# A change to a kernel

A Trainium2 kernel in Tile for eight cores. Each change is traced through the code before it is run; then its result is given, and at the end why.

## The inputs

From the reference program:

~~~python
kernel_name = 'mk_seq_preln_d1_jaxref_r8_90a8a0'
~~~

The reference program's inputs, by name, type and shape, before any split over the cores:

~~~text
L0_attn_hidden_states: bfloat16 [4, 512, 512]
L0_attn_Wq: bfloat16 [4096, 512]
L0_attn_Wk: bfloat16 [1024, 512]
L0_attn_Wv: bfloat16 [1024, 512]
L0_attn_Wo: bfloat16 [512, 4096]
L0_attn_Wg: bfloat16 [4096, 512]
L0_attn_Win: bfloat16 [32, 512]
L0_attn_dt_bias: bfloat16 [32]
L0_attn_A_log_bias: bfloat16 [32]
L0_attn_gnorm_w: bfloat16 [128]
L0_ffn_W: bfloat16 [512, 512]
L0_ffn_b: bfloat16 [512]
L0_ffn_Wq: bfloat16 [256, 512]
L0_ffn_Wk: bfloat16 [256, 512]
L0_ffn_A: bfloat16 [8, 16, 512]
L0_ffn_Bm: bfloat16 [8, 512, 16]
~~~

## The kernel

This version passes the check below.

~~~python
import numpy as np
import concourse.bass as bass
from concourse import mybir
from contextlib import ExitStack
F32 = mybir.dt.float32
BF = mybir.dt.bfloat16
FH = mybir.dt.float16
AF = mybir.ActivationFunctionType
OP = mybir.AluOpType
AX = mybir.AxisListType
GROUPS = [list(range(8))]
RANK = ("core_a", "core_b", "hbm")
NLE = "natural_log_exp_and_others"
def input_shard_spec():
    return {
        "L0_attn_hidden_states": (None, RANK, None),
        "L0_attn_Wq": (RANK, None),
        "L0_attn_Wk": (RANK, None),
        "L0_attn_Wv": (RANK, None),
        "L0_attn_Wg": (RANK, None),
        "L0_attn_Wo": (None, RANK),
        "L0_attn_Win": (RANK, None),
        "L0_attn_dt_bias": (RANK,),
        "L0_attn_A_log_bias": (RANK,),
        "L0_ffn_W": (RANK, None),
        "L0_ffn_Wq": (RANK, None),
        "L0_ffn_Wk": (RANK, None),
        "L0_ffn_A": (RANK, None, None),
        "L0_ffn_Bm": (RANK, None, None),
    }
def _bf16(a):
    import ml_dtypes
    return np.ascontiguousarray(a).astype(ml_dtypes.bfloat16)
def _tables():
    l = np.arange(512, dtype=np.float32)
    inv = (1.0 / 10000.0 ** (np.arange(0, 128, 2, dtype=np.float32) / 128)).astype(np.float32)
    ang = (inv[:, None] * l[None, :]).astype(np.float32)
    cos = np.concatenate([np.cos(ang), np.cos(ang)], 0)
    sin = np.concatenate([-np.sin(ang), np.sin(ang)], 0)
    rope = np.stack([cos, sin], 1).astype(np.float16)
    eye = np.eye(128, dtype=np.float32)
    one = np.ones((128, 128), np.float32)
    tri = np.triu(one)
    low = np.tril(one, -1)
    f32 = np.stack([eye, tri, low, one, -tri], 1)
    sel = np.tile(np.eye(16, 240, 112, dtype=np.float32), (8, 1))
    bft = _bf16(np.concatenate([eye, one / 128, sel], 1))
    k = np.arange(64)
    j = np.arange(128)
    dl = np.ones((80, 256), np.float16)
    dl[:64, :128] = np.minimum(j, 64)[None, :] == k[:, None] + 1
    dl[:64, 128:] = j[None, :] - 64 == k[:, None]
    dr = np.zeros((80, 4, 128), np.float16)
    dr[:64, :, :64] = np.where(k[:, None] + 1 > k[None, :], -60000.0, 0.0)[:, None, :]
    dr[:64, :, 64:] = np.where(k[:, None] > k[None, :], -60000.0, 0.0)[:, None, :]
    for s in range(2):
        for h in range(4):
            dr[72 + s * 4 + h, h] = 1.0
    dtab = np.concatenate([dl, dr.reshape(80, 512)], 1)
    return rope, f32, bft, eye.astype(np.float16), dtab
def kernel(tc, ins, outs):
    nc = tc.nc
    ins = {k: v[tuple(slice(None) for _ in v.shape)] for k, v in ins.items()}
    E_ = mybir.EngineType
    with tc.manual_schedule(engines={E_.PE, E_.Activation, E_.DVE, E_.SP, E_.Pool}):
        _body(tc, nc, ins, outs[0])
def _body(tc, nc, ins, out):
    x = ins["L0_attn_hidden_states"]
    rope_np, f32_np, bft_np, eyeh_np, dt_np = _tables()
    rope_d = nc.inline_tensor(rope_np, name="ropetab")
    f_d = nc.inline_tensor(f32_np, name="f32tab")
    b_d = nc.inline_tensor(bft_np, name="bftab")
    h_d = nc.inline_tensor(eyeh_np, name="eyeh")
    d_d = nc.inline_tensor(dt_np, name="decaytab")
    def act(o, i, f, **kw):
        return nc.scalar.activation(out=o, in_=i, func=f, **kw)
    tt = nc.vector.tensor_tensor
    mm = nc.tensor.matmul
    NG = dict(skip_group_check=True)
    with ExitStack() as es:
        const = es.enter_context(tc.sbuf_pool(name="const", bufs=1))
        big = es.enter_context(tc.sbuf_pool(name="big", bufs=1))
        work = es.enter_context(tc.sbuf_pool(name="work", bufs=2))
        dram = es.enter_context(tc.tile_pool(name="dram", bufs=1, space=bass.MemoryType.DRAM))
        ps = es.enter_context(tc.psum_pool(name="ps", bufs=1))
        BANKS = {"A": 3, "py": 2, "pm": 3}
        def psum(tag, shape, dt=F32, name="pt"):
            return ps.tile(shape, dt, name=name, tag=tag, bufs=BANKS[tag])
        esA = ExitStack()
        pa = esA.enter_context(tc.sbuf_pool(name="phaseA", bufs=1))
        nc.scalar.preload_act_table_set(NLE)
        xo = [big.tile([128, 512], BF, name=f"xo{p}") for p in range(2)]
        for p in range(2):
            nc.sync.dma_start(out=xo[p][:], in_=x[2 * p : 2 * p + 2].rearrange("b q c -> (b q) c"))
        eyeh = const.tile([128, 128], FH, name="eyeh")
        nc.scalar.dma_start(out=eyeh[:], in_=h_d[:])
        ct = const.tile([128, 496], BF, name="ct")
        nc.sync.dma_start(out=ct[:], in_=b_d[:])
        ident = ct[:, 0:128]
        ones_m = ct[:, 128:256]
        wraw = big.tile([128, 16, 512], BF, name="wraw", tag="E")
        wq, wg, wkv = wraw[:, 0:4, :], wraw[:, 4:8, :], wraw[:, 12:14, :]
        win = pa.tile([4, 512], BF, name="win")
        nc.sync.dma_start(out=wkv[:, 0, :], in_=ins["L0_attn_Wk"])
        nc.sync.dma_start(out=wkv[:, 1, :], in_=ins["L0_attn_Wv"])
        nc.sync.dma_start(out=win[:], in_=ins["L0_attn_Win"])
        nc.sync.dma_start(out=wq, in_=ins["L0_attn_Wq"].rearrange("(t p) c -> p t c", p=128))
        cs = const.tile([128, 2, 512], FH, name="cs")
        nc.sync.dma_start(out=cs[:], in_=rope_d[:])
        sm = const.tile([128, 8], BF, name="sm")
        nc.gpsimd.dma_start(out=sm[:, 0:4], in_=ins["L0_attn_dt_bias"].unsqueeze(0).to_broadcast([128, 4]))
        nc.gpsimd.dma_start(out=sm[:, 4:8], in_=ins["L0_attn_A_log_bias"].unsqueeze(0).to_broadcast([128, 4]))
        gnb = const.tile([128, 1], BF, name="gnb")
        nc.gpsimd.dma_start(out=gnb[:], in_=ins["L0_attn_gnorm_w"].unsqueeze(1))
        ft = const.tile([128, 5, 128], F32, name="ft")
        LW = pa.tile([80, 16, 256], FH, name="LW")
        BD = pa.tile([80, 16, 512], FH, name="BD")
        fa = pa.tile([16, 512], BF, name="fa")
        fb = pa.tile([128, 4, 16], BF, name="fb")
        bias = const.tile([128, 512], BF, name="bias")
        def late_loads():
            q = nc.gpsimd
            wraw2 = pa.tile([128, 8, 512], BF, name="wraw2", tag="xv")
            wo, fl = wraw2[:, 0:4, :], wraw2[:, 4, :]
            q.dma_start(out=wo, in_=ins["L0_attn_Wo"].rearrange("(t p) c -> p t c", p=128))
            q.dma_start(out=fl[0:64], in_=ins["L0_ffn_W"])
            q.dma_start(out=fl[64:96], in_=ins["L0_ffn_Wq"])
            q.dma_start(out=fl[96:128], in_=ins["L0_ffn_Wk"])
            q.dma_start(out=fa[:], in_=ins["L0_ffn_A"].rearrange("e r c -> (e r) c"))
            q.dma_start(out=fb[:], in_=ins["L0_ffn_Bm"].rearrange("e (t p) r -> p (e t) r", p=128))
            q.dma_start(out=bias[:], in_=ins["L0_ffn_b"].unsqueeze(0).to_broadcast([128, 512]))
            return wo, fl
        eps = const.tile([128, 1], F32, name="eps")
        nc.vector.memset(eps[:], 1e-5)
        one1 = const.tile([128, 1], F32, name="one1")
        nc.vector.memset(one1[:], 1.0)
        def ln_stats(src, n=128):
            st = work.tile([n, 6], F32, name="st")
            mv = work.tile([n, 2], F32, name="mv")
            nc.vector.bn_stats(out=st[:], in_=src)
            nc.vector.bn_aggr(out=mv[:], in_=st[:])
            lv = work.tile([n, 1], F32, name="lv")
            act(lv[:], mv[:, 1:2], AF.Ln, bias=eps[0:n, 0:1])
            rs = work.tile([n, 1], F32, name="rs")
            act(rs[:], lv[:], AF.Exp, scale=-0.5)
            return mv, rs
        def ln_apply(src, dst, mv, rs):
            nc.vector.tensor_scalar(
                out=dst, in0=src, scalar1=mv[:, 0:1], scalar2=rs[:, 0:1], op0=OP.subtract, op1=OP.mult
            )
        xb = [big.tile([128, 8, 256], FH, name=f"xb{b}") for b in range(4)]
        lns = [ln_stats(xo[p][:]) for p in range(2)]
        snds = []
        def send_prep(p):
            xn = work.tile([128, 512], FH, name="xn")
            ln_apply(xo[p][:], xn[:], *lns[p])
            pt = psum("A", [128, 4, 128], FH, name="pxt")
            for kt in range(4):
                nc.tensor.transpose(out=pt[:, kt, :], in_=xn[:, kt * 128 : kt * 128 + 128], identity=eyeh[:])
            for b2 in range(2):
                snd = work.tile([128, 4, 64], FH, name="snd", bufs=4)
                nc.vector.tensor_copy(out=snd[:], in_=pt[:, :, 64 * b2 : 64 * b2 + 64])
                snds.append(snd)
        def bcasts(items):
            with tc.collective(
                replica_groups=GROUPS, shared_outs=[d for d, _, _ in items], sems=len(items)
            ) as cc:
                incs = [
                    cc.remote_dma_broadcast_einops(d, s_, remote_sem=sem, repeat=pat)
                    for (d, s_, pat), sem in zip(items, cc.sems)
                ]
                for (d, _, _), sem, inc in zip(items, cc.sems, incs):
                    cc.wait_inc(sem, inc, acquire=[d])
        send_prep(0)
        send_prep(1)
        bcasts([(xb[b][:], snds[b][:].rearrange("p k q -> p (k q)"), "R p f -> S p R f") for b in range(4)])
        nc.gpsimd.dma_start(out=ft[:], in_=f_d[:])
        nc.gpsimd.dma_start(out=LW[:], in_=d_d[:, 0:256].unsqueeze(1).to_broadcast([80, 16, 256]))
        nc.gpsimd.dma_start(out=BD[:], in_=d_d[:, 256:768].unsqueeze(1).to_broadcast([80, 16, 512]))
        nc.gpsimd.dma_start(out=wg, in_=ins["L0_attn_Wg"].rearrange("(t p) c -> p t c", p=128))
        def xT(b, kt):
            return xb[b][:, :, kt * 64 : kt * 64 + 64]
        wqT = big.tile([128, 4, 512], BF, name="wqT")
        wgT = big.tile([128, 4, 512], BF, name="wgT")
        wkT = big.tile([128, 4, 128], BF, name="wkT")
        wvT = big.tile([128, 4, 132], BF, name="wvT")
        woT = big.tile([128, 4, 512], BF, name="woT")
        gnw = const.tile([128, 1], F32, name="gnw")
        mhalf = const.tile([128, 4], F32, name="mhalf")
        nc.vector.memset(mhalf[:], -0.5)
        def tr4(srcs, n=128, rows=128):
            p = psum("A", [n, 4, rows], BF, name="pw")
            for j, s in enumerate(srcs):
                nc.tensor.transpose(out=p[:, j, :], in_=s, identity=ct[0:rows, 0:rows])
            return p
        def kts(s):
            return [s[:, kt * 128 : kt * 128 + 128] for kt in range(4)]
        nc.vector.tensor_copy(out=wkT[:], in_=tr4(kts(wkv[:, 0, :]))[:])
        nc.vector.tensor_copy(out=wvT[:, :, 0:128], in_=tr4(kts(wkv[:, 1, :]))[:])
        nc.vector.tensor_copy(out=wvT[:, :, 128:132], in_=tr4(kts(win[:]), rows=4)[:])
        def wq_tr(kt):
            p = tr4([wq[:, t, kt * 128 : kt * 128 + 128] for t in range(4)])
            d = wqT[:, kt, :].rearrange("p (a b) -> p a b", a=4)
            if kt % 2:
                nc.vector.tensor_copy(out=d, in_=p[:])
            else:
                nc.scalar.copy(out=d, in_=p[:])
        nc.vector.tensor_copy(out=gnw[:], in_=gnb[:])
        def wg_tr(kt):
            p = tr4([wg[:, t, kt * 128 : kt * 128 + 128] for t in range(4)])
            nc.scalar.copy(out=wgT[:, kt, :].rearrange("p (a b) -> p a b", a=4), in_=p[:])
        def wo_tr(h):
            p = tr4([wo[:, t, h * 128 : h * 128 + 128] for t in range(4)])
            act(woT[:, h, :].rearrange("p (a b) -> p a b", a=4), p[:], AF.Copy, scale=gnw[:, 0:1])
        fs = pa.tile([128, 4, 144], BF, name="fs")
        fbs = pa.tile([16, 512], BF, name="fbs")
        fwT = big.tile([128, 8, 576], BF, name="fwT")
        bmT = big.tile([128, 512], BF, name="bmT")
        def ffn_tr():
            nc.scalar.copy(out=fs[:, :, 0:128], in_=tr4(kts(fl))[:])
            nc.scalar.copy(out=fs[:, :, 128:144], in_=tr4(kts(fa[:]), rows=16)[:])
            nc.scalar.copy(
                out=fbs[:], in_=tr4([fb[:, t, :] for t in range(4)], n=16)[:].rearrange("p a b -> p (a b)")
            )
        qT = big.tile([128, 4, 4, 512], FH, name="qT")
        kT = big.tile([128, 4, 512], FH, name="kT")
        vsb = big.tile([128, 16, 128], BF, name="vsb")
        ktok = big.tile([128, 16, 128], FH, name="ktok")
        dz = const.tile([128, 16, 4], F32, name="dz")
        def mm4(p, lts, b):
            for kt in range(4):
                mm(p, lhsT=lts(kt), rhs=xT(b, kt), start=kt == 0, stop=kt == 3)
        def swap(raw, n):
            swp = pa.tile([128, 4, 512], FH, name="swp", bufs=2)
            nc.sync.dma_start(out=swp[0:64, 0:n], in_=raw[64:128, 0:n])
            nc.sync.dma_start(out=swp[64:128, 0:n], in_=raw[0:64, 0:n])
            return swp
        def rope(dst, raw, swp, n):
            tt(out=dst, in0=raw[:, 0:n], in1=cs[:, 0:1, :].to_broadcast([128, n, 512]), op=OP.mult)
            yield
            tt(out=swp[:, 0:n], in0=swp[:, 0:n], in1=cs[:, 1:2, :].to_broadcast([128, n, 512]), op=OP.mult)
            tt(out=dst, in0=dst, in1=swp[:, 0:n], op=OP.add)
            yield
        def k_proj(b, raw):
            p = psum("A", [128, 512], name="pk")
            mm4(p[:], lambda kt: wkT[:, kt, :], b)
            nc.scalar.copy(out=raw[:, b % 2, :], in_=p[:])
        def v_proj(b, xvf):
            for t2 in range(2):
                p = psum("A", [128, 2, 132], name="pv")
                for u in range(2):
                    t = 2 * t2 + u
                    for kt in range(4):
                        mm(
                            p[:, u, :], lhsT=xvf[:, kt, 128 * t : 128 * t + 128], rhs=wvT[:, kt, :],
                            start=kt == 0, stop=kt == 3,
                        )
                c = 4 * b + 2 * t2
                nc.vector.tensor_copy(out=dz[:, c : c + 2, :], in_=p[:, :, 128:132])
                nc.scalar.copy(out=vsb[:, c : c + 2, :], in_=p[:, :, 0:128])
        def k_tok(b):
            p = psum("A", [128, 4, 128], FH, name="pkt")
            for t in range(4):
                nc.tensor.transpose(out=p[:, t, :], in_=kT[:, b, t * 128 : t * 128 + 128], identity=eyeh[:])
            nc.vector.tensor_copy(out=ktok[:, 4 * b : 4 * b + 4, :], in_=p[:])
        ea = const.tile([128, 4], F32, name="ea")
        act(ea[:], sm[:, 4:8], AF.Exp)
        kropes = []
        for pr in range(2):
            raw = pa.tile([128, 4, 512], FH, name="raw", bufs=2)
            xvw = pa.tile([128, 2, 4, 512], FH, name="xv")
            for b in (2 * pr, 2 * pr + 1):
                nc.vector.tensor_copy(
                    out=xvw[:, b % 2].rearrange("p k (r q) -> p k r q", q=64),
                    in_=xb[b][:].rearrange("p r (k q) -> p k r q", q=64),
                )
                k_proj(b, raw)
                v_proj(b, xvw[:, b % 2])
                wq_tr(b)
            swp = swap(raw, 2)
            r = rope(kT[:, 2 * pr : 2 * pr + 2, :], raw, swp, 2)
            next(r)
            kropes.append(r)
        raws = {}
        def q_proj(b, hs):
            if b not in raws:
                raws[b] = pa.tile([128, 4, 512], FH, name="raw", bufs=2)
            for h in hs:
                p = psum("A", [128, 512], name="pq")
                mm4(p[:], lambda kt: wqT[:, kt, h * 128 : h * 128 + 128], b)
                nc.scalar.copy(out=raws[b][:, h, :], in_=p[:])
        gsd = dram.tile([2, 16, 4, 3, 128], FH, name="gsd")
        egd = dram.tile([16, 4, 128], FH, name="egd")
        eG = big.tile([128, 16, 512], FH, name="eG", tag="eG")
        wdec = const.tile([128, 16, 4], F32, name="wdec")
        dec = const.tile([128, 16, 4], F32, name="dec")
        def c64(name):
            return pa.tile([128, 16, 4], F32, name=name)
        def decays():
            z = c64("z")
            tt(out=z[:], in0=dz[:], in1=sm[:, 0:4].unsqueeze(1).to_broadcast([128, 16, 4]), op=OP.add)
            az = c64("az")
            nc.vector.scalar_tensor_tensor(out=az[:], in0=z[:], scalar=-1.0, in1=z[:], op0=OP.mult, op1=OP.min)
            ez = c64("ez")
            act(ez[:], az[:], AF.Exp)
            lz = c64("lz")
            act(lz[:], ez[:], AF.Ln, bias=one1[:, 0:1])
            yield
            dt = c64("dt")
            nc.vector.scalar_tensor_tensor(out=dt[:], in0=z[:], scalar=0.0, in1=lz[:], op0=OP.max, op1=OP.add)
            dtc = c64("dtc")
            nc.vector.tensor_scalar_max(out=dtc[:], in0=dt[:], scalar1=1e-19)
            l3 = pa.tile([128, 2, 64], F32, name="l3")
            act(l3[:], dtc[:].rearrange("p a b -> p (a b)").unsqueeze(1).to_broadcast([128, 2, 64]), AF.Ln)
            g = c64("g")
            nc.vector.scalar_tensor_tensor(
                out=g[:], in0=dt[:], scalar=-1.0, in1=ea[:].unsqueeze(1).to_broadcast([128, 16, 4]),
                op0=OP.mult, op1=OP.mult,
            )
            g3 = pa.tile([128, 2, 64], F32, name="g3")
            nc.vector.tensor_scalar_max(
                out=g3[:], in0=g[:].rearrange("p a b -> p (a b)").unsqueeze(1).to_broadcast([128, 2, 64]), scalar1=-200.0
            )
            yield
            g3f = g3[:].rearrange("p a b -> p (a b)")
            l3f = l3[:].rearrange("p a b -> p (a b)")
            pg = psum("pm", [128, 4, 128], name="pgt")
            pt = pg[:, 3, :].rearrange("p (w a b) -> p w a b", w=2, b=4)
            mm(pg[:, 0, :], lhsT=g3f, rhs=ft[:, 1, :], start=True, stop=True, **NG)
            mm(pg[:, 1, :], lhsT=g3f, rhs=ft[:, 4, :], start=False, stop=False, **NG)
            mm(pg[:, 1, :], lhsT=l3f, rhs=ft[:, 0, :], start=False, stop=True, **NG)
            mm(pg[:, 3, 0:64], lhsT=ft[:, 2, :], rhs=g3[:, 0, :], start=False, stop=True, **NG)
            mm(pg[:, 3, 64:128], lhsT=ft[:, 3, :], rhs=g3[:, 0, :], start=False, stop=True, **NG)
            gs = pa.tile([128, 3, 128], FH, name="gs")
            nc.vector.tensor_copy(out=gs[:, 0:2], in_=pg[:, 0:2, :])
            tt(out=gs[64:128, 0:2], in0=pg[64:128, 0:2, :], in1=gs[64:128, 0:2], op=OP.subtract)
            wd = c64("wd")
            tt(out=wd[:], in0=l3[:, 0, :].rearrange("p (a b) -> p a b", b=4), in1=pt[:, 0], op=OP.add)
            nc.vector.tensor_copy(out=gs[:, 2], in_=gs[:, 1])
            eg = pa.tile([64, 128], FH, name="eg")
            act(eg[:], pg[0:64, 0, :], AF.Exp)
            act(dec[:], pt[:, 1], AF.Exp)
            act(wdec[:], wd[:], AF.Exp)
            nc.sync.dma_start(
                out=gsd[:].rearrange("s c h w i -> (s c h) (w i)"), in_=gs[:].rearrange("p w i -> p (w i)")
            )
            nc.sync.dma_start(out=egd[:].rearrange("c h i -> (c h) i"), in_=eg[:])
            yield
        def decay_loads():
            for s in range(2):
                r = 72 + s * 4
                nc.sync.dma_start(
                    out=LW[r : r + 4], in_=gsd[s, :, :, 1:3, :].rearrange("c h w i -> h c (w i)")
                )
            for h in range(4):
                nc.sync.dma_start(
                    out=BD[64 + 2 * h : 66 + 2 * h, :, h * 128 : h * 128 + 128], in_=gsd[:, :, h, 0, :]
                )
        def load_eG(pr):
            nc.sync.dma_start(
                out=eG[:, 8 * pr : 8 * pr + 8, :].rearrange("p c f -> p (c f)"),
                in_=egd[8 * pr : 8 * pr + 8].rearrange("c h i -> (c h i)").unsqueeze(0).to_broadcast([128, 4096]),
            )
        S = big.tile([128, 4, 3, 512], BF, name="S")
        xss = {}
        def xs_scale(b):
            for n in range(3):
                c = 4 * b + n
                xs = pa.tile([128, 4, 128], BF, name="xs", bufs=4)
                for h in range(4):
                    eng = nc.vector if h < 2 else nc.gpsimd
                    eng.tensor_scalar_mul(out=xs[:, h, :], in0=vsb[:, c, :], scalar1=wdec[:, c, h : h + 1])
                xss[c] = xs
        def states(b, n):
            c = 4 * b + n
            pc = psum("pm", [128, 4, 128], name="pc")
            mm(pc[:], lhsT=ktok[:, c, :], rhs=xss.pop(c)[:], start=True, stop=True)
            if n == 0:
                nc.scalar.copy(out=S[:, b, 0, :], in_=pc[:].rearrange("p a b -> p (a b)"))
            else:
                for h in range(4):
                    hs = slice(h * 128, h * 128 + 128)
                    nc.vector.scalar_tensor_tensor(
                        out=S[:, b, n, hs], in0=S[:, b, n - 1, hs], scalar=dec[:, c, h : h + 1],
                        in1=pc[:, h, :], op0=OP.mult, op1=OP.add,
                    )
        wo, fl = late_loads()
        chain = decays()
        next(chain)
        q_proj(0, range(0, 2))
        next(chain)
        next(kropes[0])
        next(kropes[1])
        q_proj(0, range(2, 4))
        next(chain)
        swp0 = swap(raws[0], 4)
        k_tok(0)
        k_tok(1)
        q_proj(1, range(0, 2))
        xs_scale(0)
        decay_loads()
        r0 = rope(qT[:, 0], raws[0], swp0, 4)
        next(r0)
        k_tok(2)
        k_tok(3)
        for n in (2, 3):
            q_proj(1, [n])
            wg_tr(2 * n - 4)
            wg_tr(2 * n - 3)
        swp1 = swap(raws[1], 4)
        load_eG(0)
        next(r0)
        E = big.tile([128, 16, 4, 128], BF, name="E", tag="E")
        def decay(c):
            pd = psum("A", [128, 4, 128], name="pd")
            for a in range(2):
                sl = slice(64 * a, 64 * a + 64)
                mm(
                    pd[:, :, sl], lhsT=LW[:, c, 128 * a : 128 * a + 128],
                    rhs=BD[:, c, :].rearrange("p (h i) -> p h i", h=4)[:, :, sl], start=True, stop=True, **NG,
                )
            act(E[:, c], pd[:], AF.Exp)
        for n in range(4):
            q_proj(2, [n])
            if n < 3:
                states(0, n)
            decay(2 * n)
            decay(2 * n + 1)
        swp2 = swap(raws[2], 4)
        load_eG(1)
        r1 = rope(qT[:, 1], raws[1], swp1, 4)
        next(r1)
        next(r1)
        xs_scale(1)
        r2 = rope(qT[:, 2], raws[2], swp2, 4)
        next(r2)
        for n in range(4):
            q_proj(3, [n])
            decay(8 + 2 * n)
            decay(9 + 2 * n)
            if n == 1:
                next(r2)
            if n >= 1:
                states(1, n - 1)
        swp3 = swap(raws[3], 4)
        xs_scale(2)
        r3 = rope(qT[:, 3], raws[3], swp3, 4)
        gate = big.tile([128, 4, 4, 512], BF, name="gate")
        def scores(c):
            b, tk = c // 4, slice(c % 4 * 128, c % 4 * 128 + 128)
            psc = psum("pm", [128, 4, 128], name="psc")
            mm(psc[:], lhsT=kT[:, b, tk], rhs=qT[:, b, :, tk], start=True, stop=True)
            tt(out=E[:, c], in0=psc[:], in1=E[:, c], op=OP.mult)
            if c % 4:
                e = eG[:, c, :].rearrange("p (h i) -> p h i", h=4)
                nc.gpsimd.tensor_tensor(out=e, in0=qT[:, b, :, tk], in1=e, op=OP.mult)
        def gate_unit(u):
            b, h = u // 4, u % 4
            p = psum("A", [128, 512], name="pg")
            mm4(p[:], lambda kt: wgT[:, kt, h * 128 : h * 128 + 128], b)
            act(gate[:, b, h, :], p[:], AF.Silu)
            scores(u)
        def chunk_a(c):
            b, n = c // 4, c % 4
            py = psum("py", [128, 4, 128], name="py")
            mm(py[:], lhsT=vsb[:, c, :], rhs=E[:, c], start=True, stop=True, **NG)
            if n > 0:
                for h in range(4):
                    hs = slice(h * 128, h * 128 + 128)
                    mm(py[:, h, :], lhsT=S[:, b, n - 1, hs], rhs=eG[:, c, hs], start=False, stop=True, **NG)
            act(E[:, c], py[:], AF.Square)
            g = gate[:, b, :, n * 128 : n * 128 + 128]
            tt(out=g, in0=py[:], in1=g, op=OP.mult)
        rss, y2s, parts = {}, {}, {}
        def rstd(c):
            ms = psum("pm", [128, 4], name="ms")
            for h in range(4):
                mm(ms[:, h : h + 1], lhsT=E[:, c, h, :], rhs=ones_m[:, 0:1], start=True, stop=True, **NG)
            me = work.tile([128, 4], F32, name="me")
            nc.vector.tensor_scalar_add(out=me[:], in0=ms[:], scalar1=1e-5)
            rss[c] = work.tile([128, 4], BF, name="rss", bufs=5)
            nc.gpsimd.tensor_tensor(out=rss[c][:], in0=me[:], in1=mhalf[:], op=OP.pow)
        def chunk_c(c):
            b, n = c // 4, c % 4
            if n == 0:
                y2s[b] = pb.tile([128, 4, 4, 128], BF, name="y2")
            pr_ = psum("pm", [128, 4, 128], name="prr")
            for h in range(4):
                mm(
                    pr_[:, h, :], lhsT=rss[c][:, h : h + 1].to_broadcast([128, 128]), rhs=ident,
                    start=True, stop=True, **NG,
                )
            g = gate[:, b, :, n * 128 : n * 128 + 128]
            y2 = y2s[b]
            for a in range(2):
                w16 = slice(16 * (2 * n + a), 16 * (2 * n + a) + 16)
                tt(
                    out=y2[:, :, :, w16],
                    in0=g[:, :, 64 * a : 64 * a + 64].rearrange("p h (t u) -> p h t u", u=16),
                    in1=pr_[:, :, 64 * a : 64 * a + 64].rearrange("p h (t u) -> p h t u", u=16),
                    op=OP.mult,
                )
        def wo_piece(b, t, done):
            nt = 2 if b == 3 else 4
            if t % nt == 0:
                parts[b] = pb.tile([128, nt, 512], BF, name="part", tag=f"part{nt}")
            po = psum("A", [128, 512], name="po")
            for h in range(4):
                mm(po[:], lhsT=y2s[b][:, h, t, :], rhs=woT[:, h, :], start=h == 0, stop=h == 3)
            nc.scalar.copy(out=parts[b][:, t % nt, :], in_=po[:])
            if t % nt == nt - 1:
                done(b, parts[b], t + 1 - nt)
        red = big.tile([128, 512], BF, name="red")
        def reduce_rows(b, part, t0):
            dst = red[64 * b : 64 * b + 64, :]
            ctx = ExitStack()
            cc = ctx.enter_context(
                tc.collective(replica_groups=GROUPS, shared_outs=[dst], shared_ins=[part[:]], sems=1)
            )
            (s,) = cc.sems
            inc = cc.remote_dma_broadcast_einops(
                dst, part[:], remote_sem=s, reduce="R (S p) t c -> S (t p) c", op=OP.add
            )
            def finish():
                cc.wait_inc(s, inc, acquire=[dst], acquire_for_writing=[part[:]])
                ctx.close()
            pending.append(finish)
        pending = []
        def ffn(p2, groups, dst, early):
            n = 128
            px = psum(p2, [n, 512], name="px")
            pkh = psum(p2, [n, 8, 48], name="pkh")
            for g, addends in enumerate(groups):
                for i, (lt, rh) in enumerate(addends):
                    mm(px[:], lhsT=lt, rhs=rh, start=i + g == 0, stop=False, **NG)
                if g + 1 < len(groups):
                    yield
            mv, rs = ln_stats(px[:], n)
            xn = pb.tile([n, 512], FH, name="xnf")
            ln_apply(px[:], xn[:], mv, rs)
            yield
            pft = psum("A", [128, 4, n], FH, name="pft")
            for kt in range(4):
                nc.tensor.transpose(out=pft[:, kt, :], in_=xn[:, kt * 128 : kt * 128 + 128], identity=eyeh[0:n, 0:n])
            xT_ = pb.tile([128, 4, n], FH, name="xTf")
            nc.vector.tensor_copy(out=xT_[:], in_=pft[:])
            yield
            pq = psum("A", [n, 8, 32], name="pqf")
            for d, o, w in ((pkh, 96, 48), (pq, 64, 32)):
                for kt in range(4):
                    a = kt * 144 + o
                    mm(d[:], lhsT=xT_[:, kt, :], rhs=fwT[:, :, a : a + w], start=kt == 0, stop=kt == 3)
            ksb = pb.tile([n, 8, 48], F32, name="ksb")
            nc.scalar.copy(out=ksb[:], in_=pkh[:])
            pr_ = pb.tile([n, 8, 32], F32, name="prod")
            nc.vector.scalar_tensor_tensor(
                out=pr_[:], in0=pq[:], scalar=float(1.0 / np.sqrt(32.0)), in1=ksb[:, :, 0:32], op0=OP.mult, op1=OP.mult
            )
            sc = work.tile([n, 8], F32, name="scf")
            nc.vector.tensor_reduce(out=sc[:], in_=pr_[:], axis=AX.X, op=OP.add)
            mx = work.tile([n, 1], F32, name="mx")
            nc.vector.tensor_reduce(out=mx[:], in_=sc[:], axis=AX.X, op=OP.max, negate=True)
            ex = work.tile([n, 8], F32, name="ex")
            sm_ = work.tile([n, 1], F32, name="smx")
            act(ex[:], sc[:], AF.Exp, bias=mx[:, 0:1], accum_out=sm_[:])
            yield
            hT = pb.tile([128, n], BF, name="hT")
            def head():
                rv = work.tile([n, 1], F32, name="rv")
                nc.vector.reciprocal(out=rv[:], in_=sm_[:])
                hw = pb.tile([n, 8, 16], BF, name="hw")
                nc.vector.scalar_tensor_tensor(
                    out=hw[:], in0=ksb[:, :, 32:48], scalar=rv[:, 0:1], in1=ex[:].unsqueeze(2).to_broadcast([n, 8, 16]),
                    op0=OP.mult, op1=OP.mult,
                )
                pht = psum("A", [128, n], BF, name="pht")
                nc.tensor.transpose(out=pht[:], in_=hw[:].rearrange("p a b -> p (a b)"), identity=ct[0:n, 0:n])
                nc.vector.tensor_copy(out=hT[:], in_=pht[:])
            if early:
                head()
                yield
            for kt in range(4):
                o = kt * 144
                mm(px[:], lhsT=xT_[:, kt, :], rhs=fwT[:, :, o : o + 64], start=False, stop=False, **NG)
            if not early:
                yield
                head()
            mm(px[:], lhsT=hT[:], rhs=bmT[:], start=False, stop=True, **NG)
            yield
            yo = pb.tile([128, 512], BF, name="yo")
            tt(out=yo[:], in0=px[:], in1=bias[:], op=OP.add)
            yos[dst] = yo
            yield
        yos = {}
        def run(g, k):
            for _ in range(k):
                next(g)
        def a2a(b, part, t0):
            cc, sem = tail
            d = rx[b][:, t0 : t0 + part.shape[1], :]
            i = b - 2 + t0 // 2
            incs[i] = cc.remote_dma_broadcast_einops(
                d.rearrange("p t c -> p (t c)"), part[:].rearrange("p t c -> p (t c)"), remote_sem=sem[i],
                rearrange="R (S p) f -> S (R p) f",
            )
        def arrive(b, t0, nt):
            cc, sem = tail
            i = b - 2 + t0 // 2
            cc.wait_inc(sem[i], incs[i], acquire=[rx[b][:, t0 : t0 + nt, :]])
        def gather(pr, i):
            cc, sem = tail
            for b2 in range(2):
                b = 2 * pr + b2
                incs["g", b] = cc.remote_dma_broadcast_einops(
                    alls[:, b, :], yos[pr][64 * b2 : 64 * b2 + 64], remote_sem=sem[i + b2], repeat="R (a j) c -> S (R a) (j c)",
                    sizes={"j": 4},
                )
            for b2 in range(2):
                b = 2 * pr + b2
                cc.wait_inc(sem[i + b2], incs["g", b], acquire=[alls[:, b, :]])
                nc.sync.dma_start(out=out[b].rearrange("(p j) c -> p (j c)", j=4), in_=alls[:, b, :])
        rx, incs = {}, {}
        esT = ExitStack()
        for u in range(27):
            if u < 16:
                gate_unit(u)
            if 4 <= u < 20:
                chunk_a(u - 4)
            if u == 0 or u == 2:
                next(r3)
            if u == 1:
                ffn_tr()
            if 2 <= u < 5:
                states(2, u - 2)
            elif 6 <= u < 9:
                states(3, u - 6)
            if u == 5:
                xs_scale(3)
            if 3 <= u < 7:
                wo_tr(u - 3)
            if u == 7:
                bcasts(
                    [
                        (fwT[:], fs[:].rearrange("p a b -> p (a b)"), "R p f -> S p R f"),
                        (bmT[:], fbs[:], "R p f -> S (R p) f"),
                    ]
                )
            if u == 8:
                esA.close()
                pb = es.enter_context(tc.sbuf_pool(name="phaseB", bufs=2, reuse_waits="tile"))
            if u == 18:
                nc.scalar.preload_act_table_set(NLE)
            if u == 21:
                alls = big.tile([128, 4, 2048], BF, name="alls", tag="eG")
                for b in (2, 3):
                    rx[b] = pb.tile([128, 4, 512], BF, name=f"rx{b}", bufs=1)
            if u in (18, 22):
                pending.pop()()
            if u == 22:
                cc = esT.enter_context(
                    tc.collective(
                        replica_groups=GROUPS, shared_outs=[rx[2][:], rx[3][:], alls[:]], sems=7,
                    )
                )
                tail = cc, cc.sems
            if 5 <= u < 21:
                rstd(u - 5)
            if u in (8, 9):
                chunk_c(u - 8)
            if 9 <= u < 23:
                chunk_c(u - 7)
            if u == 24:
                f0 = ffn("py", [[(ident, red[:]), (ident, xo[0][:])]], 0, True)
            if u in (24, 26):
                run(f0, 1)
            if 11 <= u:
                wo_piece((u - 11) // 4, (u - 11) % 4, reduce_rows if u < 19 else a2a)
        def arrived(b, ts):
            os_ = [64 * (b - 2) + 16 * t for t in ts]
            return [(ct[:, 368 - o : 496 - o], rx[b][:, t, :]) for o, t in zip(os_, ts)]
        f1 = ffn(
            "pm", [[(ident, xo[1][:])] + arrived(2, range(4)), arrived(3, (0, 1)), arrived(3, (2, 3))], 1, False
        )
        run(f0, 1)
        arrive(2, 0, 4)
        run(f1, 1)
        arrive(3, 0, 2)
        run(f1, 1)
        run(f0, 1)
        arrive(3, 2, 2)
        run(f1, 1)
        run(f0, 1)
        run(f1, 1)
        run(f0, 1)
        gather(0, 3)
        run(f1, 4)
        gather(1, 5)
        esT.close()
~~~

## The check

Each version is built for the chip and then run in the instruction-level simulator with its race detector on. The run must end, and the outputs must be finite and agree with the reference within bounds. A version can fail by a data race, a semaphore race, a deadlock, NaN or inf, wrong values, a read of memory that it has not written, or a refusal by the build. The simulator fills memory that was never written with NaN and refuses most reads of bytes that still belong to an earlier tile. Tile gives a tile its slot at its first write; tiles of one tag take their slots in the order in which the code first writes them, while other ready work may be reordered; a deadlock over slots is found when the kernel is built.

## Change 1, to the kernel above

~~~diff
--- before.py
+++ after.py
@@ -1,6 +1,8 @@
 import numpy as np
 import concourse.bass as bass
 from concourse import mybir
+from concourse.libnrt import get_dma_mask_from_physical
+from concourse.replica_groups import CoreAddress, logical_to_physical_core_id
 from contextlib import ExitStack
 F32 = mybir.dt.float32
 BF = mybir.dt.bfloat16
@@ -609,16 +611,22 @@
             cc.wait_inc(sem[i], incs[i], acquire=[rx[b][:, t0 : t0 + nt, :]])
         def gather(pr, i):
             cc, sem = tail
-            for b2 in range(2):
-                b = 2 * pr + b2
-                incs["g", b] = cc.remote_dma_broadcast_einops(
-                    alls[:, b, :], yos[pr][64 * b2 : 64 * b2 + 64], remote_sem=sem[i + b2], repeat="R (a j) c -> S (R a) (j c)",
-                    sizes={"j": 4},
-                )
-            for b2 in range(2):
-                b = 2 * pr + b2
-                cc.wait_inc(sem[i + b2], incs["g", b], acquire=[alls[:, b, :]])
-                nc.sync.dma_start(out=out[b].rearrange("(p j) c -> p (j c)", j=4), in_=alls[:, b, :])
+            al = alls[:, pr]
+            for arm in tc.SwitchCoreId([mybir.EngineType.Pool, mybir.EngineType.SP]):
+                rank = arm.logical % 8
+                phys = [logical_to_physical_core_id(arm.logical - rank + r, arm.node_id_4) for r in range(8)]
+                masks = [get_dma_mask_from_physical(p, phys[0]) for p in phys]
+                to = CoreAddress.from_physical(phys[0])
+                cc.remote_dma(
+                    al[:, rank, :], yos[pr][:], remote_sem=sem[i], pid=to.pnc, routing_id=to.rid,
+                    dma_engine_mask=masks[rank],
+                )
+                if rank == 0:
+                    cc.wait_inc(sem[i], sum(bin(m).count("1") for m in masks), acquire=[al])
+                    for b2 in range(2):
+                        nc.sync.dma_start(
+                            out=out[2 * pr + b2].rearrange("(r q) c -> q r c", q=64), in_=al[64 * b2 : 64 * b2 + 64],
+                        )
         rx, incs = {}, {}
         esT = ExitStack()
         for u in range(27):
@@ -651,7 +659,7 @@
             if u == 18:
                 nc.scalar.preload_act_table_set(NLE)
             if u == 21:
-                alls = big.tile([128, 4, 2048], BF, name="alls", tag="eG")
+                alls = big.tile([128, 2, 8, 512], BF, name="alls", tag="eG")
                 for b in (2, 3):
                     rx[b] = pb.tile([128, 4, 512], BF, name=f"rx{b}", bufs=1)
             if u in (18, 22):
@@ -659,7 +667,7 @@
             if u == 22:
                 cc = esT.enter_context(
                     tc.collective(
-                        replica_groups=GROUPS, shared_outs=[rx[2][:], rx[3][:], alls[:]], sems=7,
+                        replica_groups=GROUPS, shared_outs=[rx[2][:], rx[3][:], alls[:]], sems=5,
                     )
                 )
                 tail = cc, cc.sems
@@ -694,5 +702,5 @@
         run(f0, 1)
         gather(0, 3)
         run(f1, 4)
-        gather(1, 5)
+        gather(1, 4)
         esT.close()
~~~

### Trace

**Step 1. The hunks in order.**
- Hunk 1 imports `get_dma_mask_from_physical`, `CoreAddress` and `logical_to_physical_core_id`.
- Hunk 2 rewrites `gather`. The two `remote_dma_broadcast_einops` calls into `alls[:, b, :]` become one `cc.remote_dma` per core into `al[:, rank, :]`, inside `tc.SwitchCoreId` on Pool and SP. Only rank 0 waits and stores to `out`.
- Hunk 3 reshapes `alls` from [128, 4, 2048] to [128, 2, 8, 512], with the tag still `eG`.
- Hunk 4 lowers the tail collective's `sems` from 7 to 5.
- Hunk 5 turns `gather(1, 5)` into `gather(1, 4)`.

**Step 2. Space and slot for `alls`.** The old tile takes 4 · 2048 · 2 = 16384 bytes per partition. The new one takes 2 · 8 · 512 · 2 = 16384. `eG` is 16 · 512 · 2 = 16384 bytes. The one slot under `tag="eG"` keeps its size.

Could a remote write land while `eG` is still read? The last reader of `eG` is `chunk_a(15)` at u=19. `alls` is created at u=21 and is listed in `shared_outs=[rx[2][:], rx[3][:], alls[:]]` at u=22, before any send. The list and its order are unchanged, so the handover of the slot goes through the same collective entry, which names the whole new tile.

**Step 3. Semaphore indices.** `a2a` uses `i = b - 2 + t0 // 2`:
- b=2, t0=0 gives 0.
- b=3, t0=0 gives 1.
- b=3, t0=2 gives 2.

For b=3, `nt` is 2, so `done` is called with t0 of 0 and 2; for b=2, `nt` is 4 and t0 is 0. The gathers take `sem[3]` and `sem[4]`. Five semaphores cover indices 0 to 4, and none serves two transfers. The former 3, 4, 5 and 6 fell two to each gather; now there is one each.

**Step 4. What count does rank 0 see?** The wait is `cc.wait_inc(sem[i], sum(bin(m).count("1") for m in masks), acquire=[al])`. There are eight senders. Sender r passes `dma_engine_mask=masks[r]`, where masks[r] comes from `get_dma_mask_from_physical(p, phys[0])` with p = phys[r].

The Trainium skill says that each participating engine's last descriptor is a strongly ordered +1 landing after that engine's data, and that only the full count means that the data has landed. If a remote transfer posts one increment per engine of its mask, the sum over the eight masks is exactly the full count.

Could part of one transfer stand in for another? Only if the total could be reached early. With all eight contributions included and nothing else raising `sem[i]`, the total is reached only when the last engine has posted. How `remote_dma` posts under a mask is builder behaviour that the printed lines do not show. The sum is taken from the same list the senders index, so the two sides agree by construction.

**Step 5. Ranks and addresses.** For arm.logical = 0, rank = 0 and phys lists logical ids 0 to 7. For 3, rank = 3 and the base is 3 - 3 + 0 = 0. For 7, rank = 7 and the list again starts at 0. All arms therefore name the same phys[0] as target, and each writes its own column `al[:, rank, :]`: bytes 0–1023 for rank 0, 3072–4095 for rank 3 and 7168–8191 for rank 7 within `alls[:, pr]`. The eight writes are disjoint and cover 8 · 512 elements, all that rank 0 reads. `alls[:, 0]` and `alls[:, 1]` are disjoint too, so the second gather cannot touch bytes that the first gather's stores still read.

**Step 6. Layout of the store.** Formerly source row 4a + j went to partition 16R + a, free position j, then to output row 4(16R + a) + j = 64R + 4a + j. So source row q of rank R goes to row 64R + q.

Now partition 64·b2 + q, column r, goes through `"(r q) c -> q r c", q=64` to row 64r + q of `out[2 * pr + b2]`. For q=0, r=0 that is row 0; for q=10, r=3 it is row 202; for q=63, r=7 it is row 511. All agree. The SBUF side is 64 partitions through dim 0 and then r and c inside the row, which is legal for a DMA. Runs of 512 bf16 are 1024 bytes.

**Step 7. Source readiness and lifetime.** `yos[pr]` is written by `tt(out=yo[:], in0=px[:], in1=bias[:], op=OP.add)` in the generator's last stage. f0 takes two runs inside the loop (u=24 and 26) and four after it before `gather(0, 3)`. Its six yields with `early` set and one group are: after the layer norm, after `xT_`, after the scores, after `head`, after the px sum, after `yo`. So `yos[0]` exists. f1 has three groups and `early` False, giving two extra yields and one moved one: group 0, group 1, layer norm, xT, scores, the px sum, hT, yo. That is eight; it runs 4 before `gather(0, 3)` and 4 after. `yos[1]` exists.

Can `yo` be overwritten while a non-root core's transfer still reads it, now that such a core has no wait? The pool has bufs=2 and only two `yo` tiles are ever made, so each keeps its slot to the end. No printed line writes there.

**Step 8. Blocking by the switch.** Inside gather 0, Pool and SP enter arms. On rank 0 one of them waits for all eight sends. Can another core's send depend on rank 0 moving past that wait? The remaining f1 runs use PE, DVE and ACT only, and every incoming f1 transfer was already received by `arrive(3, 2, 2)` before `gather(0, 3)`. The data that all cores' sends for gather 0 need is their own `yos[0]`. Rank 0's own send precedes its wait. No cycle forms; gather 1 repeats the pattern.

**Step 9. Removed waits on ranks 1 to 7.** These cores lose `wait_inc` on the gather semaphores and their stores to `out`. Nothing is sent to them on `sem[3]` or `sem[4]`, so no increment is left unconsumed there. They also never read `alls`.

Their own `out` stays unwritten. Does the check read it? The code has an `input_shard_spec` and no output spec, and the former version wrote identical full results on each core. Whether only the first core's copy is compared is not printed, so the question stays open.

**Step 10. Transposes next to remote writes.** The Trainium skill warns of crossbar transposes in flight with remote writes; the tail issues only PE transposes and plain DMAs, so the condition does not arise.

**Step 11. Weighing.** Indices, layout, slot and source lifetime all close on printed lines; the count does too if a remote transfer posts one increment per engine of its mask. The riskiest new access is rank 0's read of `al`, closed by `cc.wait_inc(..., acquire=[al])` with the sum over all eight masks. Two other open risks remain: outputs on the seven silent cores, which would show as unwritten memory or NaN if compared, and the builder's treatment of a remote transfer inside a core switch. No printed line turns either into a failure, so the forecast is a pass with moderate confidence.

Verdict before the run: it passes the check (chance of passing: 66 in 100).

### Result

The version passed the check.

## Why change 1 passed

A near version read memory that it had not written, or went out of bounds:

~~~text
concourse.bass_interp.WorkerFailure: Worker process crashed during simulation: 2 (exit code 1), 3 (exit code 1), 4 (exit code 1), 5 (exit code 1), 6 (exit code 1), 7 (exit code 1), 8 (exit code 1)
Worker 2 raised RuntimeError: Attempt to read data for sbuf tensor alls_1450 (id: 143) accessed memory that's potentially conflicting with
- eG_394 (line 296, id: 64)
(The other workers' errors are in this exception's `raised`, and on stderr.)
~~~

From that version to this one:

~~~diff
--- before.py
+++ after.py
@@ -613,5 +613,5 @@
             cc, sem = tail
             al = alls[:, pr]
-            for arm in tc.SwitchCoreId([mybir.EngineType.Pool]):
+            for arm in tc.SwitchCoreId([mybir.EngineType.Pool, mybir.EngineType.SP]):
                 rank = arm.logical % 8
                 phys = [logical_to_physical_core_id(arm.logical - rank + r, arm.node_id_4) for r in range(8)]
@@ -624,8 +624,8 @@
                 if rank == 0:
                     cc.wait_inc(sem[i], sum(bin(m).count("1") for m in masks), acquire=[al])
-            for b2 in range(2):
-                nc.sync.dma_start(
-                    out=out[2 * pr + b2].rearrange("(r q) c -> q r c", q=64), in_=al[64 * b2 : 64 * b2 + 64],
-                )
+                    for b2 in range(2):
+                        nc.sync.dma_start(
+                            out=out[2 * pr + b2].rearrange("(r q) c -> q r c", q=64), in_=al[64 * b2 : 64 * b2 + 64],
+                        )
         rx, incs = {}, {}
         esT = ExitStack()
~~~

Each core sends its `yos[pr]` to the core at `phys[0]`, so `alls` is filled on rank 0 only. The place where this could most easily break is the store to `out`: on the seven other cores `alls` is never written, and its bytes still belong to `eG`, whose slot it shares through `tag="eG"`.

The near version stood exactly there. Its stores followed the switch, which covered Pool alone, so every core read `al`. Workers 2 to 8 crashed. Worker 2's message names the pair: a read of `alls_1450` on memory conflicting with `eG_394`. The other six messages are not printed; the same pair is likely. Worker 1 is absent from the list, which fits rank 0 as the only receiver.

Two edits prevent this. The stores now sit under `if rank == 0:`, and SP joins `tc.SwitchCoreId([mybir.EngineType.Pool, mybir.EngineType.SP])`, so the `nc.sync.dma_start` lies in an arm on its own engine.

On rank 0, `cc.wait_inc(..., acquire=[al])` executes nothing itself; it makes the later stores from `al` wait for the total over all eight masks. The deciding rule, that bytes of an earlier tile may not be read, comes from the check and the message.

The trace in hindsight. The forecast was right. Step 9 decided it: ranks 1 to 7 "never read `alls`". The trace did not name the `eG` bytes a read there would meet, and though steps 1 and 8 list SP in the switch, it did not say that the stores' confinement to rank 0 rests on that.

Step 8 has one false statement: transfers "already received by `arrive(3, 2, 2)`". `arrive` only declares a count; f1's matmuls on `rx[3]` wait for it. No cycle follows, since `wait_inc` holds no engine here and, of the instructions in `gather`, only rank 0's stores wait for its count.

Recounted and right: 16384 bytes for both tile shapes, six f0 yields, eight f1 yields, row 202.

Step 4 rested on unprinted posting under a mask, and step 9 left open whether seven unwritten outputs matter. The pass settles both for this check, not for the chip.

To carry over. When a gather to all cores becomes a gather to one root, check that every read of the receive buffer is confined to the root's arm, with the reading engine listed in the switch; elsewhere the gather writes nothing to the buffer, and where its slot held an earlier tile the bytes still belong to that tile.
